# A change to a kernel

A Trainium2 kernel in raw Bass. Each change is traced through the code before it is run; then its result is given, and at the end why.

## The inputs

From the reference program:

~~~python
kernel_name = 'mk_prb_d1_jaxref_r8_3d8673'
~~~

The reference program's inputs, by name, type and shape:

~~~text
L0_attn_x: float32 [2, 1024, 256]
L0_attn_qkv_w: float32 [16, 48]
L0_attn_conv_w0: float32 [8, 1, 3, 3]
L0_attn_conv_b0: float32 [8]
L0_attn_conv_w1: float32 [8, 1, 3, 3]
L0_attn_conv_b1: float32 [8]
L0_attn_proj_w: float32 [16, 16]
L0_attn_proj_b: float32 [16]
L0_attn_ln_w: float32 [16]
L0_attn_ln_b: float32 [16]
L0_ffn_gate_weight: float32 [16, 256]
L0_ffn_e_score_correction_bias: float32 [16]
L0_ffn_gate_proj: float32 [16, 176, 256]
L0_ffn_up_proj: float32 [16, 176, 256]
L0_ffn_down_proj: float32 [16, 256, 176]
L0_ffn_shared_gate_w: float32 [352, 256]
L0_ffn_shared_up_w: float32 [352, 256]
L0_ffn_shared_down_w: float32 [256, 352]
~~~

## The kernel

This version passes the check below. Parts that the changes do not touch are left out, as marked.

~~~python
from contextlib import ExitStack
import concourse.bass as bass
from concourse import mybir
F32 = mybir.dt.float32
F32R = mybir.dt.float32r
I32 = mybir.dt.int32
ALU = mybir.AluOpType
ACT = mybir.ActivationFunctionType
AX = mybir.AxisListType
P = 128
B = 2
ROWS = 1024
H = 256
KT = H // P
T = B * ROWS
C = 16
TOK = H // C
WIN = 8
HD = C // 2
NE = 16
TOP = 6
I = 176
HALF = I // 2
SI = 2 * I
NBLK = 4
BT = T // NBLK
TILES = BT // P
SHARED = -(-SI // P)
UNITS = SHARED * NBLK
UP = 2 * KT * P
WTILE = UP + H
LN_EPS = 1e-5
COMBO = 3 * HD * P
NT = T * TOP // P + NE - 1
RT = NT + 1
KEEP = 8
REC = KT * 2 * I + 2 * H
XW = H + NE
RING = 7
LEAD = 4
LANES = 6
FLIGHT_AHEAD, FLIGHT = 2, 3
PACED = 40
YRING = 4
WINDOW_OPS = (41, 41, 41, 41)
AHEAD = 11
SENT_BY = 32
MARKS = (5, 9, 12, 14, 15, 16)
PARTS = 7
READY = {0: MARKS[0] * TOP, MARKS[0] * TOP - NE + 1: MARKS[1] * TOP, MARKS[1] * TOP - NE + 1: TOK * TOP}
DONE = {first: min(mark * TOP + NE - 1, NT) for first, mark in zip((0,) + MARKS[1:], MARKS[1:])}
C_QKV, C_PROJ, C_GATE = 0, 3 * C, 4 * C
C_ROW = C_GATE + KT * NE
R_BIAS, R_LNW, R_LNB, R_PB, R_CW, R_CB = 0, NE, NE + C, NE + 2 * C, NE + 3 * C, NE + 3 * C + 6 * HD
CONSTS = C_ROW + R_CB + 1
WARM_UP, KEEP_WARM = 22, 10
VISITS = C // 2
SHARED_NORMS = range(4, VISITS)
LTS = 4
ROWS_AT = 6
QKV_JOBS = B * WIN * 2
EARLY_JOBS = QKV_JOBS // 2
FIRST_JOBS = 3
LO_POOL = 2
SILS = 3
ROUTE_PLAN = {-1: 23, 0: 1, 1: 17, 2: 14, 3: 12, 4: 12}
HEADS_PLAN = {7: 1, 8: 2, 9: 2, 10: 1, 11: 1}
TAIL = NE - 2
XCHUNKS = ((0, 4), (4, 10), (10, 16))
OUT_CHUNKS = ((0, 4), (4, 8), (8, 12), (12, 15), (15, 16))
ATTX_AT = {40: ((0, 0),), 41: ((0, 1),), 42: ((0, 2),), 43: ((0, 3),), 44: ((1, 0),), 45: ((1, 1),), 46: ((1, 2),), 47: ((1, 3),),
           65: ((2, 0),), 66: ((2, 1),), 67: ((2, 2),), 68: ((2, 3),), 84: ((3, 0), (3, 1)), 85: ((3, 2), (3, 3))}
TRANSPOSES_AT = {50: (0,), 51: (1,), 52: (2,), 53: (3,), 54: (4,), 55: (5,), 56: (6,), 57: (7,),
                 87: (8, 9), 88: (10, 11), 89: (12, 13), 90: (14, 15)}
XN_AT = 87
XN_OUT_AT = 32
ZEROS_AT = 6
ZT = 3
PROJECTIONS_AT = {91 + j: (j,) for j in range(8)}
PROJECTION_WEIGHTS_AT = range(85, 89)
NORM_AT = 100
GROUPS = ((0, 3), (3, 6), (6, 9), (9, 12), (12, 14), (14, 15), (15, 16))
WIDE = 3
FETCHES = tuple((first, last, k) for first, last in GROUPS for k in range(TOP))
FEW, PLACES = 4, 7
ADD_AT = {}
for _n in range(24):
    ADD_AT.setdefault(76 + 14 * _n // 9, []).append(_n)
def place_of(n):
    return n % FEW if n < 2 * FEW else n % PLACES
def before_at(n):
    return next((m for m in range(n - 1, -1, -1) if place_of(m) == place_of(n)), None)
def fetched(n):
    return sum(last - first for first, last, _ in (FETCHES[m] for m in range(n + 1) if place_of(m) == place_of(n)))
def quota_until(t):
    return min(sum(WINDOW_OPS) - AHEAD, 7 * min(t, SENT_BY) // 4 + (19 * max(t - SENT_BY, 0) + 9) // 10)
def attention_quota(t):
    return quota_until(t + 1) - quota_until(t)
def late_jobs(s):
    if s not in range(5):
        return (), (), ()
    n = FIRST_JOBS + (0, 2, 4, 7, 10)[s]
    return ((n,), (), (n + 1,)) if s < 2 else ((n,), (n + 1,), (n + 2,))
def on_vector(n):
    return n >= EARLY_JOBS and n % 4 == 3
def job(n):
    if n < EARLY_JOBS:
        return 0, n // 2, n % 2
    return 1, n % WIN, (n - EARLY_JOBS) // WIN
class Tally:
    def __init__(self):
        self.n = 0
    def add(self, k=1):
        self.n += k
    def value(self):
        return self.n
def build(nc, x, wall, wexp, consts, out):
    ctx = ExitStack()
    with ctx:
        cursor = [16512]
        def at(name, shape, dt=F32, offset=None):
            size = 4
            for n in shape[1:]:
                size *= n
            if offset is None:
                offset = cursor[0]
                cursor[0] += -(-size // 32) * 32
            return nc.alloc_sbuf_tensor_at(name, shape, dt, offset=offset)
        def sem(name):
            return ctx.enter_context(nc.semaphore(name))
        xn_dram = nc.dram_tensor("xn_dram", [T, H], F32).ap()
        xs_dram = nc.dram_tensor("xs_dram", [NT * P, XW], F32).ap()
        y_dram = nc.dram_tensor("y_dram", [NT * P, H], F32).ap()
        yacc = at("yacc", [P, TOK * H])
        prod_at = cursor[0]
        prod = at("prod", [P, 2, HD * P])
        upto_c = at("upto_c", [P, NE, TOK], F32R, prod_at + 1792 * 4)
        sc = at("sc", [P, HD * P])
        cst = at("cst", [P, CONSTS])
        ident = at("ident", [P, P])
        mask8 = at("mask8", [P, WIN])
        stats = at("stats", [P, TOK, 6])
        mv = at("mv", [P, TOK, 2])
        rstd = at("rstd", [P, TOK])
        expo = at("expo", [P, 8])
        idle = at("idle", [P, 1])
        gw = at("gw", [P, KT, 2 * NE], F32R)
        lane_f = at("lane_f", [P, 1])
        slot_i = at("slot_i", [P, KEEP * TOK], I32)
        w_row = at("w_row", [1, RT], I32)
        e_row = at("e_row", [1, RT], I32)
        blk_at = cursor[0]
        blk_hi = at("blk_hi", [P, 3 * C * WIN], F32R)
        blk_lo = at("blk_lo", [P, 3 * C * WIN], F32R)
        spare = at("spare", [P, WIDE * H], F32, blk_at)
        assert cursor[0] == blk_at + 4 * WIDE * H
        q_at = cursor[0]
        qkv = at("qkv", [P, 2 * B * COMBO])
        after_q, cursor[0] = cursor[0], q_at + 2 * COMBO * 4
        raw_at = cursor[0]
        raw = at("raw", [P, SHARED, WTILE])
        w_lo = at("w_lo", [P, SHARED, WTILE], F32R, raw_at)
        w_hi = at("w_hi", [P, SHARED, WTILE], F32R)
        in_hi = at("in_hi", [P, 2, BT], F32R)
        zrow = at("zrow", [P, XW])
        assert cursor[0] <= after_q, cursor[0] - after_q
        cursor[0] = after_q
        xrow = at("xrow", [P, C * XW])
        t_at = cursor[0]
        xT_hi = at("xT_hi", [P, KT, T], F32R)
        xT_lo = at("xT_lo", [P, KT, T], F32R)
        after_t, cursor[0] = cursor[0], t_at
        xg = at("xg", [P, RING, XW])
        assert cursor[0] <= t_at + T * 4
        cursor[0] = t_at + T * 4
# ... lines 176 to 199 left out
        selm = at("selm", [P, TOK * NE], F32R)
        ediag = at("ediag", [P, P], F32R)
        whole = at("whole", [P, (len(MARKS) + 1) * NE], I32)
        assert cursor[0] <= after_w, cursor[0] - after_w
        cursor[0] = after_w
        assert cursor[0] <= 229344, cursor[0]
        guA = [ctx.enter_context(nc.psum_tensor(f"gate{i}", [P, BT], F32)) for i in range(2)]
        guB = [ctx.enter_context(nc.psum_tensor(f"up{i}", [P, BT], F32)) for i in range(2)]
        ps_y = ctx.enter_context(nc.psum_tensor("ps_y", [P, TILES * H], F32))
        misc = [ctx.enter_context(nc.psum_tensor(f"misc{i}", [P, 512], F32)) for i in range(2)]
        x_in = [sem(f"x_in{i}") for i in range(len(XCHUNKS))]
        cst_in, xn_out = sem("cst_in"), sem("xn_out")
        first_zeros, more_zeros = sem("first_zeros"), sem("more_zeros")
        xn_in, out_sp, out_act, w_in, tail_in = sem("xn_in"), sem("out_sp"), sem("out_act"), sem("w_in"), sem("tail_in")
        raw_in = [sem(f"raw_in{i}") for i in range(SHARED)]
        sent = [sem(f"sent{i}") for i in range(LANES)]
        xg_in = [sem(f"xg_in{i}") for i in range(RING)]
        put = [sem(f"put{i}") for i in range(YRING)]
        got = [sem(f"got{i}") for i in range(PLACES)]
        added = sem("added")
        masks, zeros, gen, stat = sem("masks"), sem("zeros"), sem("gen"), sem("stat")
        rstd_ok, shift_ok, xn_ok, xn_odd = sem("rstd_ok"), sem("shift_ok"), sem("xn_ok"), sem("xn_odd")
        proj_ok, gw_ok, blk_ok, tp, hi_ok, lo_ok = sem("proj_ok"), sem("gw_ok"), sem("blk_ok"), sem("tp"), sem("hi_ok"), sem("lo_ok")
        lt_ps, lt_sb, both_ok, logit_ps, sig_ok = sem("lt_ps"), sem("lt_sb"), sem("both_ok"), sem("logit_ps"), sem("sig_ok")
        qkv_ps, qkv_ok, qkv_odd = sem("qkv_ps"), sem("qkv_ok"), sem("qkv_odd")
        tables, tri_ok, sel_ok, prefix_ps, ediag_ok, erow_ps, rows_ok = (
            sem("tables"), sem("tri_ok"), sem("sel_ok"), sem("prefix_ps"), sem("ediag_ok"), sem("erow_ps"), sem("rows_ok"))
        slots_ok, weights_ok, norm_ok = sem("slots_ok"), sem("weights_ok"), sem("norm_ok")
        wsplit_hi, wsplit_lo = sem("wsplit_hi"), sem("wsplit_lo")
        g_ps, u_ps, sil_ok, m_ok, ihi_ok, ilo_ok, ilo_dve = (
            sem("g_ps"), sem("u_ps"), sem("sil_ok"), sem("m_ok"), sem("ihi_ok"), sem("ilo_ok"), sem("ilo_dve"))
        d_ok, y_ok = sem("d_ok"), sem("y_ok")
        first_ps, second_ps, xt_sb, gate_ok, mid_ok, it_sb, y_sb = (
            sem("first_ps"), sem("second_ps"), sem("xt_sb"), sem("gate_ok"), sem("mid_ok"), sem("it_sb"), sem("y_sb"))
        step, sub_ok, exp_ok, att_ok, attx_ok = sem("step"), sem("sub_ok"), sem("exp_ok"), sem("att_ok"), sem("attx_ok")
        at_ps, at_sb, z_ps, z_sb, sq_ok = sem("at_ps"), sem("at_sb"), sem("z_ps"), sem("z_sb"), sem("sq_ok")
        var_ok, dev_ok = sem("var_ok"), sem("dev_ok")
        row = cst[:, C_ROW:CONSTS]
        begins = sc[:, 0:5 * (PARTS + 1) * NE].rearrange("p (n e) -> p n e", n=5)
        seg = sc[:, HD * P - TOK * NE:]
        xw = xrow[:, :].rearrange("p (c w) -> p c w", w=XW)
        attT = qkv[:, 0:4096].rearrange("p (m h r) -> p m h r", h=2, m=16)
        Z = qkv[:, 4096:8192]
        xn2 = qkv[:, 8192:12288]
        SC, VAL, PAIR, GS, GR, BEAT, EIGHT, SUM, ONE, TWO = 0, 256, 512, 896, 960, 1024, 1280, 1408, 1536, 1792
        MORE, SAME, COUNT = 512, 768, 1024
        prodf = prod[:, :, :].rearrange("p a b -> p (a b)")
        def area(a, n):
            return prodf[:, a:a + n]
        def ce(a):
            return area(a, 256).rearrange("p (c e) -> p c e", e=NE)
        def lane_runs():
            return [(slice(32 * a + b, 32 * a + 32, 2), b, slice(a, 64, 4)) for a in range(4) for b in range(B)]
        def by_lane(table, b, r):
            return table[ROWS * b:ROWS * (b + 1), :].rearrange("(c r) w -> r c w", c=C)[r]
        places = [gat[:, i, :] for i in range(FEW - 1)] + [spare[:, :], sc[:, 0:WIDE * H]] + [prod[:, i, H:H + WIDE * H] for i in range(2)]
        def bank(n):
            return (misc[1][:, :], ps_y[:, 0:2 * H], ps_y[:, 2 * H:4 * H])[n % 3]
        def normed(engine, n):
            both = sum(m in SHARED_NORMS for m in range(n + 1))
            engine.wait_ge(xn_ok, 2 * (n + 1) - both)
            if n in SHARED_NORMS:
                engine.wait_ge(xn_odd, both)
        def lt_bank(n):
            return (guA[0], guA[1], guB[0], guB[1])[n % LTS][0:2 * NE, 0:2 * P]
        def job_bank(n):
            if FIRST_JOBS <= n < EARLY_JOBS:
                return misc[1][:, :]
            if n < FIRST_JOBS:
                return (misc[1][:, :], ps_y[:, 0:2 * H], ps_y[:, 2 * H:4 * H])[n]
            return (misc[1][:, :], misc[0][:, :], ps_y[:, 0:2 * H], ps_y[:, 2 * H:4 * H])[n % 4]
        def qkv_home(bt, i, jh, br):
            c0 = (bt * 2 + br) * COMBO
            home = qkv[:, c0:c0 + COMBO].rearrange("p (t d k) -> p t d k", t=3, d=HD)
            if br == 0:
                return home[:, :, :, i * 16 + jh * 8:i * 16 + jh * 8 + 8]
            return home.rearrange("p t d (j i) -> p i t d j", i=WIN)[:, i, :, :, jh * 8:jh * 8 + 8]
        def rounds(t, later):
            return t + later + 3
        def landed(engine, lanes, n):
            for i, lane in enumerate(lanes):
                if len(range(i, n, LANES)):
                    engine.wait_ge(lane, 16 * len(range(i, n, LANES)))
        def zero_tiles(engine, t0, t1, done):
            engine.dma_start(xs_dram[t0 * P:t1 * P, :].rearrange("(t p) w -> p t w", p=P),
                             zrow[:, :].unsqueeze(1).to_broadcast([P, t1 - t0, XW])).then_inc(done, 16)
        def zeros_left(engine):
            engine.wait_ge(first_zeros, 16)
            engine.wait_ge(more_zeros, 16 * ((NT - DONE[0]) // ZT))
        def load_x(engine, n, b_of):
            c0, c1 = XCHUNKS[n]
            for run, b, r in lane_runs():
                if b == b_of:
                    engine.dma_start(yacc[run, c0 * H:c1 * H].rearrange("p (c w) -> p c w", w=H),
                                     x[b].rearrange("(c r) w -> r c w", c=C)[r, c0:c1, :]).then_inc(x_in[n], 16)
        def store_out(engine, i, b, done):
            c0, c1 = OUT_CHUNKS[i]
            engine.wait_ge(norm_ok, (c1 - 1) // TILES + 1)
            engine.wait_ge(added, TOP * sum(first < c1 for first, _ in GROUPS))
            for run, b_of, r in lane_runs():
                if b_of == b:
                    engine.dma_start(out[b].rearrange("(c r) w -> r c w", c=C)[r, c0:c1, :],
                                     yacc[run, c0 * H:c1 * H].rearrange("p (c w) -> p c w", w=H)).then_inc(done, 16)
        block = ctx.enter_context(nc.Block())
        @block.sync
        def _(sp):
            for n in range(len(XCHUNKS)):
                load_x(sp, n, 0)
                if n == 1:
                    sp.dma_start(cst[:, :], consts).then_inc(cst_in, 16)
            for m in range(SHARED):
                sp.dma_start(raw[:, m, :], wall[m]).then_inc(raw_in[m], 16)
            sp.wait_ge(zeros, 1)
            zero_tiles(sp, 0, DONE[0], first_zeros)
            for e in range(TAIL):
                sp.dma_start(wrec[:, e * REC:(e + 1) * REC], wexp[:, e * REC:(e + 1) * REC]).then_inc(w_in, 16)
            for n, t in enumerate(range(DONE[0], NT, ZT)):
                sp.wait_ge(m_ok, ZEROS_AT + n * (UNITS - ZEROS_AT) // ((NT - DONE[0]) // ZT))
                zero_tiles(sp, t, t + ZT, more_zeros)
            sp.wait_ge(d_ok, UNITS)
            sp.wait_ge(erow_ps, 1)
            sp.wait_ge(rows_ok, 2)
            sp.wait_ge(weights_ok, 1)
            sp.wait_ge(m_ok, UNITS)
            sp.dma_start(wrec[:, TAIL * REC:], wexp[:, TAIL * REC:]).then_inc(tail_in, 16)
            sp.wait_ge(qkv_ps, QKV_JOBS - WIN)
            def load_tile(t):
                if t in READY:
                    landed(sp, sent, READY[t])
                if t >= RING:
                    sp.wait_ge(mid_ok, t - RING + 1)
                sp.dma_start(xg[:, t % RING, :], xs_dram[t * P:(t + 1) * P, :]).then_inc(xg_in[t % RING], 16)
            def store_tile(t):
                sp.wait_ge(y_sb, t + 1)
                sp.dma_start(y_dram[t * P:(t + 1) * P, :], y_s[:, t % YRING, :]).then_inc(put[t % YRING], 16)
            for t in range(LEAD):
                load_tile(t)
            for t in range(NT + 3):
                if t + LEAD < NT:
                    load_tile(t + LEAD)
                if t >= 3:
                    store_tile(t - 3)
                if t - XN_OUT_AT in range(2 * 4):
                    run, b, r = lane_runs()[t - XN_OUT_AT]
                    sp.dma_start(by_lane(xn_dram, b, r), xw[run, :, 0:H]).then_inc(xn_out, 16)
                if XN_AT <= t < XN_AT + 2 * 4:
                    sp.wait_ge(attx_ok, 16)
                    sp.wait_ge(xn_out, 16 * 8)
                    run, b, r = lane_runs()[t - XN_AT]
                    sp.dma_start(xn2[run, :], xn_dram[ROWS * b:ROWS * (b + 1), :].rearrange("(k m) w -> k (m w)", m=TOK)[r]
                                 ).then_inc(xn_in, 16)
            for i in range(len(OUT_CHUNKS)):
                store_out(sp, i, 0, out_sp)
            sp.wait_ge(out_sp, 16 * 4 * len(OUT_CHUNKS))
            for i in range(YRING):
                sp.wait_ge(put[i], 16 * len(range(i, NT, YRING)))
        @block.gpsimd
        def _(pool):
            nc.gpsimd.memset(ident[:, :], 0.0).then_inc(gen, 1)
            nc.gpsimd.memset(mask8[:, :], 1.0).then_inc(gen, 1)
            nc.gpsimd.memset(expo[:, :], -0.5).then_inc(gen, 1)
            nc.gpsimd.memset(zrow[:, :], 0.0).then_inc(zeros, 1)
            pool.wait_ge(gen, 3)
            nc.gpsimd.affine_select(out=ident[:, :], in_=ident[:, :], compare_op=ALU.not_equal, fill=1.0, base=0,
                                    pattern=[[-1, P]], channel_multiplier=1).then_inc(masks, 1)
            nc.gpsimd.affine_select(out=mask8[:, :], in_=mask8[:, :], compare_op=ALU.is_ge, fill=0.0, base=0,
                                    pattern=[[-C, WIN]], channel_multiplier=1).then_inc(gen, 1)
            pool.wait_ge(gen, 4)
            nc.gpsimd.affine_select(out=mask8[:, :], in_=mask8[:, :], compare_op=ALU.is_ge, fill=0.0, base=C - 1,
                                    pattern=[[C, WIN]], channel_multiplier=-1).then_inc(masks, 1)
            def power(q):
                c0, c1 = XCHUNKS[q]
                pool.wait_ge(stat, q + 1)
                nc.gpsimd.tensor_tensor(rstd[:, c0:c1], mv[:, c0:c1, 1], expo[:, 0:c1 - c0], ALU.pow).then_inc(rstd_ok, 1)
                pool.wait_ge(rstd_ok, q + 1)
                nc.gpsimd.tensor_tensor(mv[:, c0:c1, 0], mv[:, c0:c1, 0], rstd[:, c0:c1], ALU.mult).then_inc(shift_ok, 1)
            def split_lo(m):
                pool.wait_ge(wsplit_hi, m + 1)
                nc.gpsimd.tensor_tensor(w_lo[:, m, :], raw[:, m, :], w_hi[:, m, :].bitcast(F32), ALU.subtract
                                        ).then_inc(wsplit_lo, 1)
            def split_hi(m):
                pool.wait_ge(raw_in[m], 16)
                nc.gpsimd.tensor_copy(w_hi[:, m, :], raw[:, m, :]).then_inc(wsplit_hi, 1)
            def lo(u):
                pool.wait_ge(ihi_ok, u + 1)
                nc.gpsimd.tensor_tensor(in_lo[:, u % SILS, :], sil[:, u % SILS, :], in_hi[:, u % 2, :].bitcast(F32), ALU.subtract
                                        ).then_inc(ilo_ok, 1)
            nc.gpsimd.memset(prod[:, 1, 0:P], 1.0).then_inc(gen, 1)
            nc.gpsimd.memset(seg[:, :], 1.0).then_inc(gen, 1)
            nc.gpsimd.iota(lane_f[:, :], [[0, 1]], base=0, channel_multiplier=1,
                           allow_small_or_imprecise_dtypes=True).then_inc(tables, 1)
            pool.wait_ge(gen, 6)
            nc.gpsimd.affine_select(out=prod[:, 1, P:2 * P], in_=prod[:, 1, 0:P], compare_op=ALU.is_ge, fill=0.0, base=-1,
                                    pattern=[[1, P]], channel_multiplier=-1).then_inc(tables, 1)
            nc.gpsimd.memset(seg[:, :].rearrange("p (c e) -> p c e", e=NE)[:, :, 0:1], 0.0).then_inc(tables, 1)
            for q in range(len(XCHUNKS)):
                power(q)
            split_lo(0)
            for m in range(1, SHARED):
                split_hi(m)
                split_lo(m)
            for u in range(LO_POOL):
                lo(u)
            pool.wait_ge(first_zeros, 16)
            normed(pool, VISITS - 1)
            pool.wait_ge(weights_ok, 1)
            for n in range(TOK * TOP):
                c, k = divmod(n, TOP)
                if n % (4 * TOP) == 0:
                    pool.wait_ge(slots_ok, c // 4 + 1)
                if n == MARKS[1] * TOP:
                    pool.wait_ge(more_zeros, 16 * ((NT - DONE[0]) // ZT))
                landed_one = n - (FLIGHT_AHEAD if n < PACED else FLIGHT)
                if landed_one >= 0:
                    pool.wait_ge(sent[landed_one % LANES], 16 * (landed_one // LANES + 1))
                if (n - PACED) * 3 // 5 > 0:
                    pool.wait_ge(mid_ok, (n - PACED) * 3 // 5)
                o = c * KEEP + k
                nc.gpsimd.indirect_dma_start(xs_dram[0:DONE[max(d for d in DONE if d <= c)] * P, :],
                                             bass.IndirectOffsetOnAxis(slot_i[:, o:o + 1], 0), xw[:, c, :], None
                                             ).then_inc(sent[n % LANES], 16)
            def stored(c):
                for i in range(YRING):
                    pool.wait_ge(put[i], 16 * len(range(i, DONE[c], YRING)))
            for n, (first, last, k) in enumerate(FETCHES):
                if k == 0 and first in DONE:
                    stored(first)
                if before_at(n) is not None:
                    pool.wait_ge(added, before_at(n) + 1)
                elif n >= FEW:
                    pool.wait_ge(att_ok, 2 * B)
                for c in range(first, last):
                    o, there = c * KEEP + k, (c - first) * H
                    nc.gpsimd.indirect_dma_start(places[place_of(n)][:, there:there + H], None,
                                                 y_dram[0:DONE[max(d for d in DONE if d <= first)] * P, :],
                                                 bass.IndirectOffsetOnAxis(slot_i[:, o:o + 1], 0)).then_inc(got[place_of(n)], 16)
        @block.scalar
        def _(act):
            def split_hi(m):
                act.wait_ge(raw_in[m], 16)
                nc.scalar.activation(w_hi[:, m, :], raw[:, m, :], ACT.Copy).then_inc(wsplit_hi, 1)
            def norm(n):
                act.wait_ge(shift_ok, [q for q in range(len(XCHUNKS)) if XCHUNKS[q][0] <= 2 * n][-1] + 1)
                for c in (2 * n,) if n in SHARED_NORMS else (2 * n, 2 * n + 1):
                    nc.scalar.activation(xw[:, c, 0:H], yacc[:, c * H:(c + 1) * H], ACT.Identity, bias=mv[:, c, 0:1],
                                         scale=rstd[:, c:c + 1]).then_inc(xn_ok, 1)
            def high(n):
                act.wait_ge(tp, n + 1)
                nc.scalar.activation(xT_hi[:, :, 2 * n * P:(2 * n + 2) * P].rearrange("p k (c l) -> p c k l", c=2),
                                     bank(n).rearrange("p (c k l) -> p c k l", c=2, k=KT), ACT.Copy).then_inc(hi_ok, 1)
            def logits_out(n):
                act.wait_ge(lt_ps, n + 1)
                if n >= LTS:
                    act.wait_ge(logit_ps, n - LTS + 1)
                nc.scalar.activation(lt[:, n % LTS, :], lt_bank(n), ACT.Copy).then_inc(lt_sb, 1)
            def qkv_store(n):
                bt, i, jh = job(n)
                act.wait_ge(qkv_ps, n + 1)
                src = job_bank(n)[:, 0:3 * C * WIN].rearrange("p (t r d j) -> p r t d j", t=3, r=2, j=WIN)
                for br in range(2):
                    last = nc.scalar.activation(qkv_home(bt, i, jh, br), src[:, br], ACT.Copy)
                last.then_inc(qkv_ok, 1)
            def exponentials(b):
                act.wait_ge(sub_ok, b + 1)
                nc.scalar.activation(sc[:, :], sc[:, :], ACT.Exp, scale=HD ** -0.5).then_inc(exp_ok, 1)
            def silu(u):
                act.wait_ge(g_ps, u + 1)
                if u >= SILS:
                    act.wait_ge(d_ok, u - SILS + 1)
                nc.scalar.activation(sil[:, u % SILS, :], guA[u % 2][:, :], ACT.Silu).then_inc(sil_ok, 1)
            def hi(u):
                if u >= 2:
                    act.wait_ge(d_ok, u - 1)
                act.wait_ge(m_ok, u + 1)
                nc.scalar.activation(in_hi[:, u % 2, :], sil[:, u % SILS, :], ACT.Copy).then_inc(ihi_ok, 1)
            load_x(act, 0, 1)
# ... lines 476 to 493 left out
            act.wait_ge(logit_ps, VISITS)
            nc.scalar.activation(area(SC, 256), misc[0][:, 0:TOK * NE], ACT.Sigmoid).then_inc(sig_ok, 1)
            for u in range(UNITS):
                first, second, last = late_jobs(u - 2)
# ... lines 498 to 504 left out
            hi(UNITS - 1)
            act.wait_ge(d_ok, UNITS)
            zeros_left(act)
            act.wait_ge(rows_ok, 2)
# ... lines 509 to 511 left out
            def columns(t):
                if t - 3 in EXP_AT:
                    act.wait_ge(xt_sb, t)
                act.wait_ge(second_ps, rounds(t, -2))
                nc.scalar.activation(xgT[:, t % 2, :], guB[t % 2][:, 0:H], ACT.Copy).then_inc(xt_sb, 1)
            def gate(t):
                act.wait_ge(first_ps, t + 1)
                if t >= 2:
                    act.wait_ge(mid_ok, t - 1)
                nc.scalar.activation(gate_s[:, t % 2, :], guA[t % 2][:, 0:I], ACT.Silu).then_inc(gate_ok, 1)
            def middle(t):
                if t in EXP_AT:
                    act.wait_ge(it_sb, t)
                act.wait_ge(first_ps, t + 3)
                nc.scalar.activation(interT[:, t % 2, :], ps_y[0:HALF, t % 2 * 2 * H + H:(t % 2 + 1) * 2 * H], ACT.Copy).then_inc(it_sb, 1)
            def result(t):
                if t + 2 in EXP_AT and t:
                    act.wait_ge(y_sb, t)
                act.wait_ge(second_ps, rounds(t, 3))
                if t >= YRING:
                    act.wait_ge(put[t % YRING], 16 * (t // YRING))
                elif t == 0:
                    act.wait_ge(qkv_ps, QKV_JOBS)
                nc.scalar.activation(y_s[:, t % YRING, :], ps_y[:, t % 2 * 2 * H:t % 2 * 2 * H + H], ACT.Copy).then_inc(y_sb, 1)
            def late_step(t):
                for b, piece in ATTX_AT.get(t, ()):
# ... lines 538 to 562 left out
                for j in PROJECTIONS_AT.get(t, ()):
                    act.wait_ge(z_ps, j + 1)
                    nc.scalar.activation(xrow[:, j * 512:(j + 1) * 512], misc[j % 2][:, :], ACT.Square).then_inc(sq_ok, 1)
            act.wait_ge(qkv_ps, QKV_JOBS - WIN)
            act.wait_ge(d_ok, UNITS)
            columns(0)
            columns(1)
# ... lines 570 to 582 left out
            for i in range(len(OUT_CHUNKS)):
                store_out(act, i, 1, out_act)
            act.wait_ge(out_act, 16 * 4 * len(OUT_CHUNKS))
        @block.tensor
        def _(pe):
# ... lines 588 to 590 left out
            def transposes(n):
                if n >= 3:
                    pe.wait_ge(lo_ok, n - 2)
                normed(pe, n)
                for i in range(2):
                    for k in range(KT):
                        o = (i * KT + k) * P
                        last = nc.tensor.transpose(bank(n)[:, o:o + P], xw[:, 2 * n + i, k * P:(k + 1) * P], ident[:, :])
                last.then_inc(tp, 1)
            def gate_logits(n):
                pe.wait_ge(hi_ok, n + 1)
                pe.wait_ge(gw_ok, 1)
                if n >= LTS:
                    pe.wait_ge(lt_sb, n - LTS + 1)
                for q, (xs, k) in enumerate((xs, k) for xs in (xT_hi, xT_lo) for k in range(KT)):
                    if q == KT:
                        pe.wait_ge(lo_ok, n + 1)
                    last = nc.tensor.matmul(lt_bank(n), gw[:, k, :], xs[:, k, 2 * n * P:(2 * n + 2) * P], start=(q == 0), stop=(q == 3))
                last.then_inc(lt_ps, 1)
            def logits_back(n):
                pe.wait_ge(lt_sb, n + 1)
                if n == 0:
                    pe.wait_ge(both_ok, 1)
                for i in range(2):
                    c = 2 * n + i
                    last = nc.tensor.matmul(misc[0][:, c * NE:(c + 1) * NE], lt[:, n % LTS, i * P:(i + 1) * P], both[:, :],
                                            start=True, stop=True, skip_group_check=True)
                last.then_inc(logit_ps, 1)
            def qkv_job(n):
                bt, i, jh = job(n)
                if n == 0:
                    pe.wait_ge(blk_ok, 1)
                    pe.wait_ge(lo_ok, VISITS)
                if n < FIRST_JOBS:
                    before = -1
                elif n < EARLY_JOBS:
                    before = n - 1 if n > FIRST_JOBS else 0
                else:
                    before = n - 4 if n >= EARLY_JOBS + 4 else EARLY_JOBS - 1
                if n == EARLY_JOBS + 1:
                    pe.wait_ge(rows_ok, 2)
                if n == EARLY_JOBS + 2:
                    pe.wait_ge(y_ok, NBLK)
                if before >= 0:
                    if on_vector(before):
                        pe.wait_ge(qkv_odd, (before - EARLY_JOBS) // 4 + 1)
                    else:
                        pe.wait_ge(qkv_ok, before + 1 - max(before + 1 - EARLY_JOBS, 0) // 4)
                for q, (xs, ws) in enumerate(((xT_hi, blk_hi), (xT_lo, blk_hi), (xT_hi, blk_lo))):
                    last = nc.tensor.matmul(job_bank(n)[:, 0:3 * C * WIN], xs[:, jh, 2 * i + bt:T:16], ws[:, :], start=(q == 0), stop=(q == 2))
                last.then_inc(qkv_ps, 1)
            def prefix():
                pe.wait_ge(tri_ok, 1)
                wide = TOK * NE
                pe.wait_ge(sel_ok, 1)
                nc.tensor.matmul(misc[0][:, 0:wide], tri[:, :], selm[:, :], start=True, stop=False, skip_group_check=True)
                pe.wait_ge(sel_ok, 2)
                nc.tensor.matmul(misc[0][:, NE:wide].rearrange("p (c e) -> p c e", e=NE), all1[:, :],
                                 upto_c[:, :, 0:TOK - 1].rearrange("p e c -> p c e"), start=False, stop=True, skip_group_check=True)
                for n, mark in enumerate(MARKS):
                    last = nc.tensor.matmul(misc[0][:, wide + n * NE:wide + (n + 1) * NE], all1[:, :], upto_c[:, :, mark - 1],
                                            start=True, stop=True, skip_group_check=True)
                last.then_inc(prefix_ps, 1)
            def expert_rows():
                pe.wait_ge(ediag_ok, 1)
                nc.tensor.matmul(misc[0][:, 384:512], all1[:, :], ediag[:, :], start=True, stop=True,
                                 skip_group_check=True).then_inc(erow_ps, 1)
            def gate_up(u, between):
                tile, b = u % SHARED, u // SHARED
                if u >= 2:
                    pe.wait_ge(m_ok, u - 1)
                else:
                    pe.wait_ge(lt_sb, VISITS)
                pe.wait_ge(lo_ok, VISITS if b else 2)
                pe.wait_ge(wsplit_lo, tile + 1)
                for a, (ps, done) in enumerate(((guA[u % 2], g_ps), (guB[u % 2], u_ps))):
# ... lines 667 to 674 left out
            def down(u):
# ... lines 676 to 679 left out
                if u == 0:
                    pe.wait_ge(lo_ok, VISITS)
                    pe.wait_ge(qkv_ok, FIRST_JOBS)
                if u < LO_POOL:
                    pe.wait_ge(ilo_ok, u + 1)
# ... lines 685 to 719 left out
            def columns(t):
                pe.wait_ge(xg_in[t % RING], 16 * (t // RING + 1))
                if t >= 2:
                    pe.wait_ge(xt_sb, t - 1)
                for k in range(KT):
                    last = nc.tensor.transpose(guB[t % 2][:, k * P:(k + 1) * P], xg[:, t % RING, k * P:(k + 1) * P], ident[:, :])
                return last
            def gate_up_tile(t, record):
                pe.wait_ge(xt_sb, t + 1)
                if t >= 2:
                    pe.wait_ge(mid_ok, t - 1)
                for k in range(KT):
                    last = nc.tensor.matmul(guA[t % 2][:, 0:2 * I], xgT[:, t % 2, k * P:(k + 1) * P],
                                            wrec[:, bass.ds(record + k * 2 * I, 2 * I)], start=(k == 0), stop=(k == KT - 1))
                return last
# ... lines 735 to 745 left out
            def down_tile(t, record):
                pe.wait_ge(it_sb, t + 1)
                for k in range(2):
                    last = nc.tensor.matmul(ps_y[:, t % 2 * 2 * H:t % 2 * 2 * H + H], interT[:, t % 2, k * P:(k + 1) * P],
                                            wrec[0:HALF, bass.ds(record + KT * 2 * I + k * H, H)], start=(k == 0), stop=(k == 1))
                return last
            def transpose_attention(j):
                bt, i = divmod(j, WIN)
                pe.wait_ge(attx_ok, 8 * bt + 8)
                if j >= 2:
                    pe.wait_ge(at_sb, j - 1)
                for h in range(2):
                    a0 = bt * 2048 + i * 256 + h * P
                    last = nc.tensor.transpose(misc[j % 2][:, h * P:(h + 1) * P], xrow[:, a0:a0 + P], ident[:, :])
                last.then_inc(at_ps, 1)
# ... lines 761 to 774 left out
            held = {}
            pe.wait_ge(m_ok, UNITS)
            for n in range(EARLY_JOBS, QKV_JOBS):
                qkv_job(n)
# ... lines 779 to 804 left out
        def _(dve):
            mine = Tally()
            def do(ins):
                ins.then_inc(step, 1)
                mine.add()
            def settle(but=0):
                dve.wait_ge(step, mine.value() - but)
            def tt(o, a, b, op, but=0):
                settle(but)
                do(nc.vector.tensor_tensor(o, a, b, op))
# ... lines 815 to 825 left out
            def low(n):
                dve.wait_ge(hi_ok, n + 1)
                wide = slice(2 * n * P, (2 * n + 2) * P)
                nc.vector.tensor_tensor(xT_lo[:, :, wide].rearrange("p k (c l) -> p c k l", c=2),
                                        bank(n).rearrange("p (c k l) -> p c k l", c=2, k=KT),
                                        xT_hi[:, :, wide].bitcast(F32).rearrange("p k (c l) -> p c k l", c=2), ALU.subtract
                                        ).then_inc(lo_ok, 1)
            def norm(n):
                dve.wait_ge(shift_ok, [q for q in range(len(XCHUNKS)) if XCHUNKS[q][0] <= 2 * n][-1] + 1)
                c = 2 * n + 1
                nc.vector.tensor_scalar(xw[:, c, 0:H], yacc[:, c * H:(c + 1) * H], rstd[:, c:c + 1], mv[:, c, 0:1], ALU.mult, ALU.add
                                        ).then_inc(xn_odd, 1)
            def sum_of_both():
                dve.wait_ge(masks, 1)
                nc.vector.tensor_tensor(both[:, :], ident[0:2 * NE, 0:NE], ident[0:2 * NE, NE:2 * NE], ALU.add).then_inc(both_ok, 1)
            def gate_weights():
                dve.wait_ge(cst_in, 16)
                gate = cst[:, C_GATE:C_GATE + KT * NE].rearrange("p (k e) -> p k e", k=KT)
                do(nc.vector.tensor_copy(gw[:, :, 0:NE], gate))
                settle()
                nc.vector.tensor_tensor(gw[:, :, NE:2 * NE], gate, gw[:, :, 0:NE].bitcast(F32), ALU.subtract).then_inc(gw_ok, 1)
            def qkv_weights():
                dve.wait_ge(masks, 2)
                blk = area(PAIR, 3 * C * WIN)
                tt(blk.rearrange("p (c j) -> p c j", j=WIN),
                   cst[:, C_QKV:C_QKV + 3 * C].unsqueeze(2).to_broadcast([P, 3 * C, WIN]),
                   mask8[:, :].unsqueeze(1).to_broadcast([P, 3 * C, WIN]), ALU.mult)
                settle()
                do(nc.vector.tensor_copy(blk_hi[:, :], blk))
                settle()
                nc.vector.tensor_tensor(blk_lo[:, :], blk, blk_hi[:, :].bitcast(F32), ALU.subtract).then_inc(blk_ok, 1)
            def projection_weights():
# ... lines 858 to 879 left out
                nc.vector.tensor_tensor(prow[:, :].rearrange("p (j c) -> p j c", c=C), hi_row.unsqueeze(1).to_broadcast([2, WIN, C]),
                                        lo_row.unsqueeze(1).to_broadcast([2, WIN, C]), ALU.add).then_inc(proj_ok, 1)
            def dispatch_constants():
                dve.wait_ge(tables, 3)
                do(nc.vector.tensor_copy(all1[:, :], prod[:, 1, 0:P]))
                do(nc.vector.tensor_copy(begins[:, 0, 0:NE], zrow[:, 0:NE]))
                nc.vector.tensor_copy(tri[:, :], prod[:, 1, P:2 * P]).then_inc(tri_ok, 1)
# ... lines 887 to 901 left out
            def eights(values):
                settle()
                for c in range(TOK):
                    do(nc.vector.max(area(EIGHT + c * KEEP, KEEP), values[:, c, :]))
                    if c % 4 == 3:
                        yield
            def routing():
# ... lines 909 to 972 left out
                dve.wait_ge(prefix_ps, 1)
                do(nc.vector.tensor_copy(whole[:, 0:2 * NE], counts[:, 0:2 * NE]))
                do(nc.vector.tensor_scalar(whole[:, 2 * NE:], counts[:, NE:], P - 1.0, None, ALU.add))
                settle()
                do(nc.vector.tensor_scalar(whole[:, :], whole[:, :], 7, None, ALU.logical_shift_right))
                settle()
                do(nc.vector.tensor_copy(upto[:, every_part], whole[:, :]))
                yield
                tt(tiles[:, every_part], upto[:, every_part], upto[:, 0:PARTS * NE], ALU.subtract)
                settle()
                do(nc.vector.tensor_tensor_scan(work[:, every_part], all1[:, 0:PARTS * NE].bitcast(F32), tiles[:, every_part], 0.0,
                                                ALU.mult, ALU.add))
                tt(begin[:, every_part], work[:, every_part], tiles[:, every_part], ALU.subtract)
                tt(shift[:, every_part], begin[:, every_part], upto[:, 0:PARTS * NE], ALU.subtract)
                yield
                later = slice(2 * NE, (PARTS + 1) * NE)
                tt(work[:, later], shift[:, later], shift[:, NE:PARTS * NE], ALU.subtract)
                do(nc.vector.tensor_scalar(tiles[:, NE:PARTS * NE], upto[:, NE:PARTS * NE], float(P), None, ALU.mult))
                settle(1)
                do(nc.vector.tensor_scalar(shift[:, NE:2 * NE], shift[:, NE:2 * NE], float(P), 1.0, ALU.mult, ALU.add))
                settle()
                do(nc.vector.tensor_scalar(work[:, later], work[:, later], float(P), None, ALU.mult))
                yield
                def every(ap, n):
                    return ap[:, n * NE:(n + 1) * NE].unsqueeze(1).to_broadcast([P, TOK, NE])
                dve.wait_ge(weights_ok, 1)
                pos = misc[0][:, 0:TOK * NE].rearrange("p (c e) -> p c e", e=NE)
                beyond = (VAL, MORE, SAME, COUNT, ONE, SC)
                for n, to in enumerate(beyond):
                    do(nc.vector.tensor_tensor(ce(to), pos, every(tiles, n + 1), ALU.is_ge))
                    yield
                do(nc.vector.tensor_tensor(ce(TWO), pos, every(shift, 1), ALU.add))
                yield
                settle(1)
                for n, to in enumerate(beyond):
                    do(nc.vector.tensor_tensor(ce(to), ce(to), every(work, n + 2), ALU.mult))
                    yield
                settle(3)
# ... lines 1011 to 1047 left out
            def tile_experts():
                dve.wait_ge(weights_ok, 1)
                dve.wait_ge(erow_ps, 1)
                nc.vector.tensor_scalar(w_row[:, :], misc[0][0:1, 384:384 + RT], float(REC), None, ALU.mult).then_inc(rows_ok, 1)
                nc.vector.tensor_scalar(e_row[:, :], misc[0][0:1, 384:384 + RT], float(H), None, ALU.add).then_inc(rows_ok, 1)
            def mult(u):
                dve.wait_ge(u_ps, u + 1)
                dve.wait_ge(sil_ok, u + 1)
                nc.vector.tensor_tensor(sil[:, u % SILS, :], guB[u % 2][:, :], sil[:, u % SILS, :], ALU.mult).then_inc(m_ok, 1)
            def lo(u):
                dve.wait_ge(ihi_ok, u + 1)
                nc.vector.tensor_tensor(in_lo[:, u % SILS, :], sil[:, u % SILS, :], in_hi[:, u % 2, :].bitcast(F32), ALU.subtract
                                        ).then_inc(ilo_dve, 1)
            def y_sum(b):
                dve.wait_ge(d_ok, SHARED * (b + 1))
                for j in range(TILES):
                    c = TILES * b + j
                    acc = yacc[:, c * H:(c + 1) * H]
                    last = nc.vector.scalar_tensor_tensor(acc, ps_y[:, j * H:(j + 1) * H], row[:, R_LNB + c:R_LNB + c + 1], acc,
                                                          ALU.add, ALU.add)
                    if j + 1 < TILES:
                        do(last)
                last.then_inc(y_ok, 1)
# ... lines 1071 to 1083 left out
            def qkv_store(n):
                bt, i, jh = job(n)
                dve.wait_ge(qkv_ps, n + 1)
                src = job_bank(n)[:, 0:3 * C * WIN].rearrange("p (t r d j) -> p r t d j", t=3, r=2, j=WIN)
                for br in range(2):
                    last = nc.vector.tensor_copy(qkv_home(bt, i, jh, br), src[:, br])
                last.then_inc(qkv_odd, 1)
            def keys(ap, d):
                return ap.rearrange("p (d w k) -> p d k w", d=HD, k=WIN)[:, d]
            def attention():
                kwq = "p (k w q) -> p k w q"
                for b in range(2 * B):
# ... lines 1096 to 1102 left out
                    def score(d, but):
                        to = s if d == 0 else prod[:, d % 2, :]
                        qd = q.rearrange("p (d w q) -> p d w q", d=HD, q=WIN)[:, d]
                        tt(to.rearrange(kwq, k=WIN, q=WIN), qd.unsqueeze(1).to_broadcast([P, WIN, 16, WIN]),
                           keys(k, d).unsqueeze(3).to_broadcast([P, WIN, 16, WIN]), ALU.mult, but)
# ... lines 1108 to 1126 left out
                    settle()
                    nc.vector.tensor_tensor(sk, sk, tm.unsqueeze(1).to_broadcast([P, WIN, P]), ALU.subtract).then_inc(sub_ok, 1)
                    yield
                    br = b % 2
# ... lines 1131 to 1149 left out
                    def value(n, but):
                        pk = sk[:, n].rearrange("p (w q) -> p w q", q=WIN)
                        vk = vv.rearrange("p (d w k) -> p k d w", d=HD, k=WIN)[:, n]
                        tt(prod[:, n % 2, :].rearrange("p (d w q) -> p d w q", d=HD, q=WIN),
                           pk.unsqueeze(1).to_broadcast([P, HD, 16, WIN]), vk.unsqueeze(3).to_broadcast([P, HD, 16, WIN]),
                           ALU.mult, but)
# ... lines 1156 to 1169 left out
            def middle(t, weight):
                dve.wait_ge(gate_ok, t + 1)
                nc.vector.scalar_tensor_tensor(inter_s[:, t % 2, :], guA[t % 2][:, I:2 * I], xg[:, t % RING, bass.ds(weight, 1)],
                                               gate_s[:, t % 2, :], ALU.mult, ALU.mult).then_inc(mid_ok, 1)
            def tile_columns(t):
                dve.wait_ge(xt_sb, t)
                dve.wait_ge(second_ps, rounds(t, -2))
                nc.vector.tensor_copy(xgT[:, t % 2, :], guB[t % 2][:, 0:H]).then_inc(xt_sb, 1)
            def tile_middle(t):
                if t:
                    dve.wait_ge(it_sb, t)
                dve.wait_ge(first_ps, t + 3)
                nc.vector.tensor_copy(interT[:, t % 2, :], ps_y[0:HALF, t % 2 * 2 * H + H:(t % 2 + 1) * 2 * H]).then_inc(it_sb, 1)
            def tile_result(t):
                if t:
                    dve.wait_ge(y_sb, t)
                dve.wait_ge(second_ps, rounds(t, 3))
                if t >= YRING:
                    dve.wait_ge(put[t % YRING], 16 * (t // YRING))
                nc.vector.tensor_copy(y_s[:, t % YRING, :], ps_y[:, t % 2 * 2 * H:t % 2 * 2 * H + H]).then_inc(y_sb, 1)
            Zt = Z.rearrange("p (t c) -> p t c", c=C)
            var = mx[:, :, :].rearrange("p h t -> p (h t)")
            dev, newton = prod[:, 0, 0:2 * P], prod[:, 1, 0:2 * P]
            def projected(j):
                dve.wait_ge(sq_ok, j + 1)
                nc.vector.tensor_tensor(Zt[:, 32 * j:32 * j + 32, :], misc[j % 2][:, :].rearrange("p (t c) -> p t c", c=C),
                                        row[:, R_LNW:R_LNW + C].unsqueeze(1).to_broadcast([P, 32, C]), ALU.mult).then_inc(z_sb, 1)
                do(nc.vector.tensor_reduce(var[:, 32 * j:32 * j + 32],
                                           xrow[:, j * 512:(j + 1) * 512].rearrange("p (t c) -> p t c", c=C), AX.X, ALU.add))
# ... lines 1199 to 1296 left out
EXP_AT = {next(t for t in range(1, NT) if quota_until(t - 1) >= sum(WINDOW_OPS[:b]) + 17 - AHEAD): b for b in range(2 * B)}
def kernel(**inputs):
# ... lines 1299 to 1302 left out
    def tiles_up(w):
        w = np.concatenate([w, np.zeros((-len(w) % P, H), w.dtype)])
        return w.reshape(-1, P, KT, P).transpose(0, 3, 2, 1)
    def tiles_down(w):
        w = np.concatenate([w, np.zeros((-len(w) % P, H), w.dtype)])
        return w.reshape(-1, P, H)
# ... lines 1309 to 1320 left out
    bias = np.tile(np.concatenate([a["L0_attn_conv_b0"], a["L0_attn_conv_b1"]]), WIN)[:, None]
    gate = a["L0_ffn_gate_weight"].T.reshape(KT, P, NE).transpose(1, 0, 2).reshape(P, KT * NE)
    consts = np.ascontiguousarray(np.concatenate(
        [np.tile(a["L0_attn_qkv_w"], (WIN, 1)), np.tile(a["L0_attn_proj_w"], (WIN, 1)), gate,
# ... lines 1325 to 1327 left out
    args = [nc.dram_tensor(k, v.shape, mybir.dt.from_np(v.dtype), kind="ExternalInput").ap() for k, v in arrays.items()]
    o = nc.dram_tensor("out", (B, ROWS, H), F32, kind="ExternalOutput").ap()
# ... lines 1330 to 1333 left out
~~~

## The check

Each version is built for the chip and then run in the instruction-level simulator with its race detector on. The run must end, and the outputs must be finite and agree with the reference within bounds. A version can fail by a data race, a semaphore race, a deadlock, NaN or inf, wrong values, a read of memory that it has not written, or a refusal by the build. The simulator fills memory that was never written with NaN and refuses most reads of bytes that still belong to an earlier tile.

## Change 1, to the kernel above

~~~diff
--- before.py
+++ after.py
@@ -60,10 +60,10 @@
 ROWS_AT = 6
 QKV_JOBS = B * WIN * 2
 EARLY_JOBS = QKV_JOBS // 2
-FIRST_JOBS = 3
+FIRST_JOBS = 6
 LO_POOL = 2
 SILS = 3
-ROUTE_PLAN = {-1: 23, 0: 1, 1: 17, 2: 14, 3: 12, 4: 12}
+ROUTE_PLAN = {-1: 23, 0: 1, 1: 18, 2: 14, 3: 12, 4: 12}
 HEADS_PLAN = {7: 1, 8: 2, 9: 2, 10: 1, 11: 1}
 TAIL = NE - 2
 XCHUNKS = ((0, 4), (4, 10), (10, 16))
@@ -74,8 +74,7 @@
                  87: (8, 9), 88: (10, 11), 89: (12, 13), 90: (14, 15)}
 XN_AT = 87
 XN_OUT_AT = 32
-ZEROS_AT = 6
-ZT = 3
+FULL = T * TOP // P
 PROJECTIONS_AT = {91 + j: (j,) for j in range(8)}
 PROJECTION_WEIGHTS_AT = range(85, 89)
 NORM_AT = 100
@@ -99,8 +98,8 @@
 def late_jobs(s):
     if s not in range(5):
         return (), (), ()
-    n = FIRST_JOBS + (0, 2, 4, 7, 10)[s]
-    return ((n,), (), (n + 1,)) if s < 2 else ((n,), (n + 1,), (n + 2,))
+    n = FIRST_JOBS + 2 * s
+    return (n,), (), (n + 1,)
 def on_vector(n):
     return n >= EARLY_JOBS and n % 4 == 3
 def job(n):
@@ -129,7 +128,7 @@
         def sem(name):
             return ctx.enter_context(nc.semaphore(name))
         xn_dram = nc.dram_tensor("xn_dram", [T, H], F32).ap()
-        xs_dram = nc.dram_tensor("xs_dram", [NT * P, XW], F32).ap()
+        xs_dram = nc.dram_tensor("xs_dram", [(NT + 1) * P, XW], F32).ap()
         y_dram = nc.dram_tensor("y_dram", [NT * P, H], F32).ap()
         yacc = at("yacc", [P, TOK * H])
         prod_at = cursor[0]
@@ -149,6 +148,7 @@
         slot_i = at("slot_i", [P, KEEP * TOK], I32)
         w_row = at("w_row", [1, RT], I32)
         e_row = at("e_row", [1, RT], I32)
+        pad_row = at("pad_row", [1, NE], I32)
         blk_at = cursor[0]
         blk_hi = at("blk_hi", [P, 3 * C * WIN], F32R)
         blk_lo = at("blk_lo", [P, 3 * C * WIN], F32R)
@@ -209,7 +209,7 @@
         misc = [ctx.enter_context(nc.psum_tensor(f"misc{i}", [P, 512], F32)) for i in range(2)]
         x_in = [sem(f"x_in{i}") for i in range(len(XCHUNKS))]
         cst_in, xn_out = sem("cst_in"), sem("xn_out")
-        first_zeros, more_zeros = sem("first_zeros"), sem("more_zeros")
+        tail_zeros, pads_ok, pad_zeros = sem("tail_zeros"), sem("pads_ok"), sem("pad_zeros")
         xn_in, out_sp, out_act, w_in, tail_in = sem("xn_in"), sem("out_sp"), sem("out_act"), sem("w_in"), sem("tail_in")
         raw_in = [sem(f"raw_in{i}") for i in range(SHARED)]
         sent = [sem(f"sent{i}") for i in range(LANES)]
@@ -237,6 +237,7 @@
         row = cst[:, C_ROW:CONSTS]
         begins = sc[:, 0:5 * (PARTS + 1) * NE].rearrange("p (n e) -> p n e", n=5)
         seg = sc[:, HD * P - TOK * NE:]
+        begins_left = sc[:, 5 * (PARTS + 1) * NE:HD * P - TOK * NE]
         xw = xrow[:, :].rearrange("p (c w) -> p c w", w=XW)
         attT = qkv[:, 0:4096].rearrange("p (m h r) -> p m h r", h=2, m=16)
         Z = qkv[:, 4096:8192]
@@ -266,7 +267,7 @@
             if FIRST_JOBS <= n < EARLY_JOBS:
                 return misc[1][:, :]
             if n < FIRST_JOBS:
-                return (misc[1][:, :], ps_y[:, 0:2 * H], ps_y[:, 2 * H:4 * H])[n]
+                return (misc[1][:, :], ps_y[:, 0:2 * H], ps_y[:, 2 * H:4 * H])[n % 3]
             return (misc[1][:, :], misc[0][:, :], ps_y[:, 0:2 * H], ps_y[:, 2 * H:4 * H])[n % 4]
         def qkv_home(bt, i, jh, br):
             c0 = (bt * 2 + br) * COMBO
@@ -284,8 +285,8 @@
             engine.dma_start(xs_dram[t0 * P:t1 * P, :].rearrange("(t p) w -> p t w", p=P),
                              zrow[:, :].unsqueeze(1).to_broadcast([P, t1 - t0, XW])).then_inc(done, 16)
         def zeros_left(engine):
-            engine.wait_ge(first_zeros, 16)
-            engine.wait_ge(more_zeros, 16 * ((NT - DONE[0]) // ZT))
+            engine.wait_ge(tail_zeros, 16)
+            engine.wait_ge(pad_zeros, 16 * NE)
         def load_x(engine, n, b_of):
             c0, c1 = XCHUNKS[n]
             for run, b, r in lane_runs():
@@ -310,12 +311,17 @@
             for m in range(SHARED):
                 sp.dma_start(raw[:, m, :], wall[m]).then_inc(raw_in[m], 16)
             sp.wait_ge(zeros, 1)
-            zero_tiles(sp, 0, DONE[0], first_zeros)
+            zero_tiles(sp, FULL, NT + 1, tail_zeros)
             for e in range(TAIL):
                 sp.dma_start(wrec[:, e * REC:(e + 1) * REC], wexp[:, e * REC:(e + 1) * REC]).then_inc(w_in, 16)
-            for n, t in enumerate(range(DONE[0], NT, ZT)):
-                sp.wait_ge(m_ok, ZEROS_AT + n * (UNITS - ZEROS_AT) // ((NT - DONE[0]) // ZT))
-                zero_tiles(sp, t, t + ZT, more_zeros)
+            sp.wait_ge(pads_ok, 1)
+            sp.wait_ge(tail_zeros, 16)
+            regs = [sp.alloc_register(f"pad_at{i}") for i in range(4)]
+            for e in range(0, NE, 4):
+                nc.sync.load(regs, pad_row[0:1, e:e + 4])
+                for reg in regs:
+                    row0 = nc.sync.snap(reg, min_val=0, max_val=NT * P)
+                    sp.dma_start(xs_dram[bass.ds(row0, P), :], zrow[:, :]).then_inc(pad_zeros, 16)
             sp.wait_ge(d_ok, UNITS)
             sp.wait_ge(erow_ps, 1)
             sp.wait_ge(rows_ok, 2)
@@ -400,15 +406,13 @@
                 split_lo(m)
             for u in range(LO_POOL):
                 lo(u)
-            pool.wait_ge(first_zeros, 16)
+            pool.wait_ge(pad_zeros, 16 * NE)
             normed(pool, VISITS - 1)
             pool.wait_ge(weights_ok, 1)
             for n in range(TOK * TOP):
                 c, k = divmod(n, TOP)
                 if n % (4 * TOP) == 0:
                     pool.wait_ge(slots_ok, c // 4 + 1)
-                if n == MARKS[1] * TOP:
-                    pool.wait_ge(more_zeros, 16 * ((NT - DONE[0]) // ZT))
                 landed_one = n - (FLIGHT_AHEAD if n < PACED else FLIGHT)
                 if landed_one >= 0:
                     pool.wait_ge(sent[landed_one % LANES], 16 * (landed_one // LANES + 1))
@@ -622,9 +626,9 @@
                     pe.wait_ge(blk_ok, 1)
                     pe.wait_ge(lo_ok, VISITS)
                 if n < FIRST_JOBS:
-                    before = -1
+                    before = n - 3
                 elif n < EARLY_JOBS:
-                    before = n - 1 if n > FIRST_JOBS else 0
+                    before = n - 1 if n > FIRST_JOBS else FIRST_JOBS - 3
                 else:
                     before = n - 4 if n >= EARLY_JOBS + 4 else EARLY_JOBS - 1
                 if n == EARLY_JOBS + 1:
@@ -993,6 +997,18 @@
                 settle()
                 do(nc.vector.tensor_scalar(work[:, later], work[:, later], float(P), None, ALU.mult))
                 yield
+                inner, end = begins_left[0:1, 0:(PARTS - 1) * NE], begins_left[0:1, (PARTS - 1) * NE:PARTS * NE]
+                do(nc.vector.tensor_tensor(inner.rearrange("p (n e) -> p n e", e=NE),
+                                           upto[0:1, NE:PARTS * NE].rearrange("p (n e) -> p n e", e=NE),
+                                           upto[0:1, PARTS * NE:].unsqueeze(1).to_broadcast([1, PARTS - 1, NE]), ALU.is_lt))
+                tt(inner, inner, work[0:1, later], ALU.mult)
+                settle()
+                do(nc.vector.tensor_reduce(end, inner.rearrange("p (n e) -> p e n", e=NE), AX.X, ALU.add))
+                tt(end, end, shift[0:1, NE:2 * NE], ALU.add)
+                settle()
+                nc.vector.scalar_tensor_tensor(pad_row[:, :], end, -1.0, counts[0:1, (len(MARKS) - 1) * NE:], ALU.add, ALU.add
+                                               ).then_inc(pads_ok, 1)
+                yield
                 def every(ap, n):
                     return ap[:, n * NE:(n + 1) * NE].unsqueeze(1).to_broadcast([P, TOK, NE])
                 dve.wait_ge(weights_ok, 1)
~~~

### Trace

1. The diff, hunk by hunk.
 - `FIRST_JOBS` goes 3 to 6, and `ROUTE_PLAN[1]` 17 to 18.
 - `ZEROS_AT` and `ZT` go. `FULL = T * TOP // P` = 96 comes.
 - `late_jobs` now gives two jobs per step.
 - `xs_dram` grows from 111 to 112 tiles. New `pad_row` is [1, 16] int32.
 - `first_zeros` and `more_zeros` become `tail_zeros`, `pads_ok` and `pad_zeros`.
 - `begins_left` is a new view of `sc`. `job_bank` takes `n % 3`.
 - `zeros_left` waits on the new semaphores.
 - The sync queue zeroes tiles 96..111, then issues 16 DMAs at register-held rows.
 - gpsimd waits `pad_zeros` 256 before scattering and loses its mid-loop zero wait.
 - `qkv_job` gets new `before` values.
 - `routing` gets five Vector instructions and one `yield`.

2. Jobs. Jobs 0..5 use misc[1], ps_y low, ps_y high, then the same again. Jobs 0, 1, 2 have `before` = -3, -2, -1, so no wait. Job 3 has `before` 0 and waits `qkv_ok` 1; job 5 waits 3. Job 6 uses misc[1], last used by job 3. Its `before = FIRST_JOBS - 3` = 3, so it waits `qkv_ok` 4. Job 7 waits 7. `down(0)` waits `qkv_ok` 6 before reusing ps_y. Each bank reuse is covered.

3. `late_jobs`: s = 0 gives 6, 7; s = 2 gives 10, 11; s = 4 gives 14, 15. The early jobs 0..15 are complete. Could job 3 on the Tensor engine wait for a ScalarE store queued behind later Tensor work? The loops that place the first stores are left out (lines 498 to 504). The printed lines show no cycle.

4. `begins_left` width: `begins` takes 5*8*16 = 640 columns, and `seg` starts at 1024-256 = 768. The view is 128 columns wide. `inner` uses 96 and `end` 16, together 112. It fits, and `inner` is written by the compare before any read. Other lines of `routing` are partly left out.

5. Operands. `upto[NE:PARTS*NE]` is 96 columns, `upto[PARTS*NE:]` is 16, and `work[later]` is 96. All views are partition 0. The last instruction takes `end` from SBUF and `counts` (read after the `prefix_ps` wait) as its other tensor. Even with `counts` in PSUM there is only one PSUM tensor input, which the Trainium skill's PSUM page allows. `tt` and `settle()` separate each write from its read: compare, multiply, reduce, add, final. The added `yield` matches 17 to 18.

6. Is the value right? A slot adds `shift*P+1` to `pos`, plus `work` for each `pos >= tiles[n]`. For an expert's last token that test is `upto[n] < upto[last]`, which is the compare used. The +1 is cancelled by `-1.0`. `counts` at columns 80..95 is mark 16, the full count. So `pad_row` is the row just after the expert's last token. For a count that is a multiple of 128, it is the next tile's first row. It is at most 111*128 = 14208, and 128 more rows end at 14336 = 112*128. Bounds hold.

7. Are all rows written? Used tiles number at least 96, since the ceilings of the counts sum to at least 12288/128. Unused tiles up to 110 lie in 96..111, zeroed by the tail DMA. The rest of each expert's last tile lies in its pad. Every other row receives a token. The zero cover is complete.

8. Waits for the zeros. sync waits `pads_ok` 1, so `pad_row` is written before the register loads. It also waits `tail_zeros` 16, so pad writes cannot meet the tail write. gpsimd waits `pad_zeros` 16*16 = 256, the full sum, before any scatter. The removed `more_zeros` wait is covered by it. Loads wait on `sent`, hence on the pads. `pads_ok` comes from DVE before anything in the printed new code that waits for a pad, so no cycle shows.

9. `zrow` lies inside the later `qkv` half. At byte 22528 of the 24576, it is overwritten by second-half jobs. ScalarE calls `zeros_left`, which covers both new semaphores. The call site on DVE for job 19 is left out, so nothing is concluded there. `pad_row` adds 64 bytes; the total cannot be formed, as lines 176 to 199 are left out.

10. Are the 16 pad DMAs ordered against one another? The loop is
 `for reg in regs: row0 = nc.sync.snap(...); sp.dma_start(xs_dram[bass.ds(row0, P), :], zrow[:, :]).then_inc(pad_zeros, 16)`.
 No wait on `pad_zeros` stands between issues. Each register group is loaded in sequence, and `snap` takes the value, so the rows are right. Each DMA writes a whole 128 rows, not just the rest of a tile.

11. Do the ranges meet? The mean count is 768 per expert, 6 tiles. Tiles are laid out part by part and, inside a part, expert by expert (the scan over `tiles`). Experts above 768 tokens open a last tile in the last part; the others opened theirs in earlier parts. Take neighbours with 780 and 772 tokens whose last tiles are k and k+1. The first pad covers 128k+12 to 128k+139. The second starts at 128(k+1)+4 = 128k+132. Rows 128k+132..139 are written twice. No overlap needs remainders that never fall along each run of neighbouring last tiles. With 16 experts at near-random remainders that is very unlikely.

12. Is that closed by the shared queue? The Trainium skill's DMA page says two DMAs through the same engine are not ordered: a later one may finish before an earlier one's write lands, and only the completion semaphore orders them. The change itself waits for `tail_zeros` on the same queue before overlapping it. The pads have no such wait. Both writers put down zeros, so values and later reads stay right. What remains is two unordered writes to the same DRAM bytes.

13. Weighing. Arithmetic, cover, bank reuse and semaphore totals close. The fault met first is the overlap of pad DMAs in `xs_dram`, present for nearly any input. Taking the register range conservatively would also make these writes conflict. The doubt is whether the detector reports equal-valued, same-queue writes at register addresses. The forecast is a data race.

Verdict before the run: it fails with a data race (chance of passing: 42 in 100).

### Result

The version failed with a data race.

~~~text
RaceCondition: Single-core race (core 0)
WRITE(xs_dram) without proper synchronization with prior op WRITE(xs_dram) that updates pad_zeros to 96, but this WRITE only waited on pad_zeros >= 0. Both are SDMA packets (numbered per (queue, engine) ring, over the whole run, in the order their producers registered them): prior is packets on HWDGE queue of SP (qSPDynamicHW) engines 0,1,2,3,4,5,6,7,8,9,10,11,12,13,14,15 (#36 on engine 0); current is packets on HWDGE queue of SP (qSPDynamicHW) engines 0,1,2,3,4,5,6,7,8,9,10,11,12,13,14,15 (#37 on engine 0): the two DMAs spray these bytes over their engines differently (or the simulator does n [cut]
Prior Instruction I-180 :  SP DMACopy out=[dt.float32@xs_dram_set:R[SP_tmp_178][[272, 128], [1, 272]], R64[SP_bcreg1_lo:SP_bcreg1_hi]] in=[dt.float32@zrow_75_set:[[272, 128], [1, 272]], R64[SP_bcreg1_lo:SP_bcreg1_hi]] queue=qSPDynamicHW mode=Copy oob_is_err=True cce_op=AluOpType.bypass single_packet=False ant_dge_precooked=True  update:S[pad_zeros]+=16
Current Instruction I-187 :  SP DMACopy out=[dt.float32@xs_dram_set:R[SP_tmp_185][[272, 128], [1, 272]], R64[SP_bcreg1_lo:SP_bcreg1_hi]] in=[dt.float32@zrow_75_set:[[272, 128], [1, 272]], R64[SP_bcreg1_lo:SP_bcreg1_hi]] queue=qSPDynamicHW mode=Copy oob_is_err=True cce_op=AluOpType.bypass single_packet=False ant_dge_precooked=True  update:S[pad_zeros]+=16
~~~

## Trying a fix

Steps 10 to 12 found it: pad DMAs of up to 128 rows overlap with no wait between them. The message names I-180, which brings `pad_zeros` to 96, and I-187, which waited only for 0. Each pad needs its predecessor's full count; the message is cut after the spray remark.

~~~diff
--- before.py
+++ after.py
@@ -320,7 +320,8 @@
             for e in range(0, NE, 4):
                 nc.sync.load(regs, pad_row[0:1, e:e + 4])
-                for reg in regs:
+                for n, reg in enumerate(regs):
                     row0 = nc.sync.snap(reg, min_val=0, max_val=NT * P)
                     sp.dma_start(xs_dram[bass.ds(row0, P), :], zrow[:, :]).then_inc(pad_zeros, 16)
+                    sp.wait_ge(pad_zeros, 16 * (e + n + 1))
             sp.wait_ge(d_ok, UNITS)
             sp.wait_ge(erow_ps, 1)
~~~

The waits count 16, 32, up to 256, one per pad, so every pad lands before the next is issued, whichever rows they share. The totals that gpsimd and `zeros_left` wait for stay 256. No printed line that feeds `pads_ok` or the pads needs later sync work, so no cycle appears. The run stopped at the sixth and seventh pads, so a later fault could still show, most likely around `zrow` reuse in left-out lines. Chance of passing: 77 in 100.

The patched version passed the check.

The run confirms that ordering the pads removes the race; the patched version was not run on a chip. It cures the fault with more order than needed: disjoint pads are chained too, and the sixteenth wait only holds later sync work. No two pads are in flight together any more; the rows that they share are still written twice, now in order. "pad DMAs of up to 128 rows" is false: each pad writes exactly 128 rows. No fault around `zrow` showed.

## Why change 1 failed

The rule is the Trainium skill's DMA page's: a later write is not ordered behind an earlier one even through one engine, and the completion semaphore is what orders them. Before the change the zero fills covered disjoint tile ranges, `0` to `DONE[0]` and then `t` to `t + ZT`.

On a chip both writes put down zeros and readers wait for the full `pad_zeros`, so the bytes would come out right; only the checker objects.

The trace in hindsight. The forecast was right, by the right cause: steps 10 to 12 decided it. Step 6 holds: `pad_row` is the row after the last token. Step 11 rests on a guess at the remainders, though its example recounts correctly. Its sentence "Experts above 768 tokens open a last tile in the last part; the others opened theirs in earlier parts" is false as a general statement: the last part runs from mark 15 to mark 16, so what decides is whether the expert's count at mark 15 had already passed the start of its last tile. The example does not need that sentence. Step 13's doubt, whether equal-valued writes at register addresses on one queue are reported, is settled: they are. Steps 3, 4, 6 and 9 rest in part on left-out lines, step 6 for what `counts` is and how a slot is summed; the patched version's pass brought no fault there to light. Step 9's position holds: `raw` and `w_hi`, at 3 tiles of 768 words, take 9216 bytes each and `in_hi` takes 4096, so `zrow` starts at byte 22528 of the 24576.

To carry over. When one block fill is replaced by several DMAs at computed rows, check whether their full windows can overlap one another; if they can, one queue does not order the writes: make the windows disjoint or put a completion wait between those that overlap. Equal data keeps the bytes right, but the check still reports the pair.
